# A change to a kernel

A Trainium2 kernel in raw Bass. Each change is traced through the code before it is run; then its result is given, and at the end why.

## The inputs

From the reference program:

~~~python
kernel_name = 'mk_xattn_ffn_d2_seqx_r8_b9f777'
~~~

The reference program's inputs, by name, type and shape:

~~~text
x: float32 [4, 256, 128]
ctx_1024: float32 [4, 256, 128]
L0_xattn_w_cq: float32 [128]
L0_xattn_b_cq: float32 []
L0_xattn_w_c: float32 [128]
L0_xattn_b_c: float32 []
L0_xattn_w_q: float32 [128]
L0_xattn_b_q: float32 []
L0_xattn_W_l: float32 [128, 512]
L0_xattn_b_l: float32 [128]
L0_ffn_Wg: float32 [128, 8]
L0_ffn_W1: float32 [8, 128, 256]
L0_ffn_W2: float32 [8, 128, 256]
L0_ffn_W3: float32 [8, 256, 128]
L1_xattn_W_q: float32 [128, 128]
L1_xattn_W_k: float32 [128, 128]
L1_xattn_W_v: float32 [128, 128]
L1_xattn_W_o: float32 [128, 128]
L1_xattn_b_o: float32 [128]
L1_ffn_kernel: bfloat16 [128, 128]
L1_ffn_input_scale: float32 [1]
L1_ffn_kernel_scale: float32 [1]
L1_ffn_bias: bfloat16 [128]
~~~

## The kernel

This version passes the check below. Parts that the changes do not touch are left out, as marked.

~~~python
import concourse.bass as bass
from concourse import mybir
from contextlib import ExitStack
P = 128
BATCH, SEQ = 4, 256
TOK = BATCH * SEQ
NT = TOK // P
TPB = SEQ // P
HALF = TOK // 2
TPH = NT // 2
E, HID = 8, 256
HB = HID // P
UNITS = 2 * E
HEADS, HD = 16, 8
HPG = 4
G = HEADS // HPG
QUAD = 32
SHIFT_ROW = 24
EPS = 1e-5
ATT_SCALE = HD ** -0.5
C_AQ, C_AK, C_ONE, C_IOTA, C_ID = 0, 1, 2, 3, 3 + E
N_CONST = C_ID + P
S_WCQ, S_WQ, S_WC, S_B, S_SIN, S_SK, N_SMALL = 0, 1, 2, 3, 6, 7, 8
def build(nc, x_d, ctx_d, ctxT_d, small_d, const_d, wl_d, bl_d, wg_d, w12_d, w3_d,
          wq_d, wk_d, wv_d, wo_d, bo_d, fk_d, fb_d, out_d):
    fp32, r32 = mybir.dt.float32, mybir.dt.float32r
    bf16, fp16 = mybir.dt.bfloat16, mybir.dt.float16
    i32, u32 = mybir.dt.int32, mybir.dt.uint32
# ... lines 29 to 32 left out
    with stack:
        def sb(name, shape, dt=fp32):
            return stack.enter_context(nc.sbuf_tensor(name, shape, dt))
        def sem(name):
            return stack.enter_context(nc.semaphore(name))
        def plain(ap):
            return ap.bitcast(fp32)
        const = sb("const", [P, N_CONST])
        small = sb("small", [P, N_SMALL])
        ident = const[:, C_ID:C_ID + P]
        ident16 = sb("ident16", [P, P], bf16)
        expo = sb("expo", [P, NT])
        wl = sb("wl", [P, 4, P])
        bl = sb("bl", [P, P])
# ... lines 47 to 49 left out
        w12raw = raw[:, 0:E * 2 * HID].rearrange("p (e c) -> p e c", e=E)
        w3raw = raw[:, E * 2 * HID:].rearrange("p (e c) -> p e c", e=E)
        w12 = sb("w12", [P, E, 2, 2 * HID], r32)
        w3 = sb("w3", [P, E, 2, HB * P], r32)
        w12s = sb("w12s", [P, 2, 2, 2 * HID], r32)
        wqkraw = sb("wqkraw", [P, 2, G * P])
        wqk = sb("wqk", [P, 2, 2, G * P], r32)
        wv = sb("wv", [P, P])
        wo = sb("wo", [P, P])
        bo = sb("bo", [P, P])
        fk = sb("fk", [P, P], bf16)
        fb = sb("fb", [P, P], bf16)
        xs = sb("xs", [P, NT, P])
        xn = sb("xn", [P, NT, P])
        xT = sb("xT", [P, 2, TOK], r32)
        ctx = sb("ctx", [P, NT, P])
        ctxT = sb("ctxT", [P, TOK])
        ctxTs = sb("ctxTs", [P, 2, TOK], r32)
        stats = sb("stats", [P, NT, 6])
        mv = sb("mv", [P, NT, 2])
        vpe = sb("vpe", [P, NT])
        rstd = sb("rstd", [P, NT])
# ... lines 72 to 76 left out
        ccT = sb("ccT", [P, TOK])
# ... lines 78 to 88 left out
        logit = sb("logit", [P, NT, E])
        top = sb("top", [P, NT, 8])
        topi = sb("topi", [P, NT, 8], u32)
        topf = sb("topf", [P, NT, 2])
        gap = sb("gap", [P, 4, NT])
        route = sb("route", [P, 3, NT, E])
        rw = sb("rw", [P, NT, E])
# ... lines 96 to 103 left out
        km = w12_flat[:, 0:G * HPG * SEQ].rearrange("p (g h k) -> p g h k", g=G, h=HPG)
# ... lines 105 to 109 left out
        ks = rest[:, 0:2 * SEQ].rearrange("p (u k) -> p u k", u=2)
# ... lines 111 to 117 left out
        rs = sb("rs", [P, 3])
        f16, xq = (cpT[:, n * HALF:(n + 1) * HALF].bitcast(bf16) for n in range(2))
        xqT, fovf = ctxT[:, 0:HALF].bitcast(bf16), ctxT[:, HALF:TOK].bitcast(fp16)
        vflat = vall[:, :, :].rearrange("p t d -> p (t d)")
        yb, yz = (vflat[:, n * HALF:(n + 1) * HALF].bitcast(bf16) for n in range(2))
        fv = ccT
# ... lines 124 to 141 stand in the diff
        def _(sp):
            sp.dma_start(xs[:, :, :], x_d).then_inc(S["ld_x"], 16)
            sp.dma_start(ctxT[:, :], ctxT_d).then_inc(S["ld_ctx"], 16)
            sp.dma_start(ctx[:, :, :], ctx_d).then_inc(S["ld_ctx"], 16)
            sp.dma_start(wl[:, :, :], wl_d).then_inc(S["ld_par"], 16)
            sp.dma_start(w12raw, w12_d).then_inc(S["ld_w"], 16)
            sp.dma_start(w3raw, w3_d).then_inc(S["ld_w"], 16)
            def stage(e, parity, reused):
                if reused:
# ... lines 151 to 157 stand in the diff
                stage(2 * i, 0, True)
                stage(2 * i + 1, 1, True)
            for h in range(2):
                sp.wait_ge(S["out_s"], h + 1)
                sp.dma_start(out_d[:, h * TPH:(h + 1) * TPH, :], res[:, h * TPH:(h + 1) * TPH, :])\
                    .then_inc(S["stored"], 16)
            sp.wait_ge(S["stored"], 32)
        @block.gpsimd
        def _(pool):
            pool.memset(expo[:, :], -0.5)
            pool.memset(negm[:, :, :], 0.0)
# ... lines 169 to 195 stand in the diff
                    if not first:
                        pool.wait_ge(S["y_ps"], n - 1)
                    pool.tensor_tensor(hids[:, p, 1, k, :], hid[:, k, :], plain(hids[:, p, 0, k, :]),
                                       ALU.subtract).then_inc(S["hid_lo"], 1)
            for n in range(4):
                hidden_lo(n, n % 2, n < 2)
            with pool.Fori(1, UNITS // 4) as i:
                for j in range(4):
                    hidden_lo(4 * i + j, j % 2, False)
# ... lines 205 to 222 stand in the diff
                pool.wait_ge(S["v_ev"], 2)
# ... lines 224 to 242 stand in the diff
            act.dma_start(small[:, :], small_d).then_inc(S["ld_par"], 16)
            act.dma_start(bl[:, :], bl_d).then_inc(S["ld_par"], 16)
            act.dma_start(wg[:, :], wg_d).then_inc(S["ld_par"], 16)
            for dst, src in ((wqkraw[:, 0, :], wq_d), (wqkraw[:, 1, :], wk_d), (wv[:, :], wv_d),
                             (wo[:, :], wo_d), (bo[:, :], bo_d), (fk[:, :], fk_d), (fb[:, :], fb_d)):
                act.dma_start(dst, src).then_inc(S["ld_att"], 16)
            act.wait_ge(S["ld_par"], 80)
            act.copy(ident16[:, :], ident).then_inc(S["ident16_s"], 1)
            for h in range(2):
                cols = slice(h * HALF, (h + 1) * HALF)
# ... lines 253 to 255 left out
                act.copy(cT[:, cols], bk[h][:, :]).then_inc(S["cT_ev"], 1)
            for t in range(NT):
                act.wait_ge(S["s_max"], t // TPB + 1)
# ... lines 259 to 269 stand in the diff
                act.activation(brow[:, b * SEQ:(b + 1) * SEQ], bk[b // 2][0:1, c0:c0 + SEQ], ACT.Exp,
                               bias=bnmax[:, b:b + 1], accum_out=bden[:, b:b + 1]).then_inc(S["row_exp"], 1)
            for b in range(BATCH):
                act.wait_ge(S["aT_ps"], b + 1)
                act.copy(attT[:, b, :, :], bk[2 + b][:, :]).then_inc(S["aT_ev"], 1)
            act.wait_ge(S["bcol_ps"], 1)
            act.copy(bcol[:, :], bk[7][:, 16:16 + NT]).then_inc(S["bcol_ev"], 1)
            for h in range(2):
                act.wait_ge(S["c2q_ps"], h + 1)
# ... lines 279 to 292 stand in the diff
                    if not first:
                        act.wait_ge(S["gate_s"], HB * (n - 1) + k + 1)
                    act.activation(tanhs[:, k, :], bk[2 * k][:, :], ACT.Tanh, scale=0.5).then_inc(S["tanh_s"], 1)
                for k in range(HB):
                    act.wait_ge(S["hid_s"], HB * n + k + 1)
# ... lines 298 to 305 stand in the diff
            for h in range(2):
                act.wait_ge(S["x3T_ps"], h + 1)
                act.copy(xT[:, 0, h * HALF:(h + 1) * HALF], bk[h][:, :]).then_inc(S["x3T_hi"], 1)
            def proj_hi(m, first):
                act.wait_ge(S["proj_ps"], m + 1)
                if not first:
                    act.wait_ge(S["ks_s"], m)
# ... lines 313 to 319 stand in the diff
                        act.wait_ge(S["pv_ps"], m - 1)
                    for a in range(2):
                        ins = act.activation(probs[:, g % 2, 2 * r + a, :, :],
# ... lines 323 to 328 stand in the diff
            def act_batch(b, first, last):
                for g in range(G):
                    m = G * b + g
                    if not (last and g >= 2):
                        proj_hi(m + 2, False)
# ... lines 334 to 344 stand in the diff
            act_batch(BATCH - 1, False, True)
# ... lines 346 to 370 stand in the diff
            dve.wait_ge(S["ld_par"], 80)
            dve.tensor_tensor(xs[:, :, :], xs[:, :, :], bl[:, :].unsqueeze(1).broadcast_to([P, NT, P]),
                              ALU.add).then_inc(S["bl_added"], 1)
# ... lines 374 to 387 left out
            for t in range(NT):
# ... lines 389 to 393 left out
                if t % 4 == 1:
                    h = t // 4
                    dve.wait_ge(S["row_ps"], h + 1)
                    dve.tensor_reduce(bnmax[:, 2 * h:2 * h + 2], bk[h][0:1, :].rearrange("p (b c) -> p b c", b=2),
# ... lines 398 to 408 stand in the diff
                cols = slice(h * HALF, (h + 1) * HALF)
                dve.wait_ge(S["c2q_ev"], h + 1)
                dve.tensor_tensor(ccT[:, cols], c2qT[:, cols], cT[:, cols], ALU.mult).then_inc(S["cc_ev"], 1)
# ... lines 412 to 415 left out
            dve.wait_ge(S["bl_added"], 1)
            for h in range(2):
                dve.wait_ge(S["z_ps"], h + 1)
# ... lines 419 to 461 stand in the diff
                    if not first:
# ... lines 463 to 469 stand in the diff
                    dve.tensor_tensor(hid[:, k, :], gated[:, k, :], bk[2 * k + 1][:, :], ALU.mult)\
                        .then_inc(S["hid_s"], 1)
            def accumulate(n, e, h, first):
                dve.wait_ge(S["y_ps"], n + 1)
                if not first:
                    dve.wait_ge(S["y_acc"], TPH * (n - 1))
                for t in range(TPH):
                    tile = h * TPH + t
# ... lines 478 to 494 stand in the diff
                dve.tensor_tensor(xT[:, 1, cols], bk[h][:, :], plain(xT[:, 0, cols]), ALU.subtract)\
                    .then_inc(S["x3T_lo"], 1)
            dve.wait_ge(S["ld_att"], 7 * 16)
            dve.tensor_tensor(xs[:, :, :], xs[:, :, :], bo[:, :].unsqueeze(1).broadcast_to([P, NT, P]),
                              ALU.add).then_inc(S["bo_added"], 1)
            def stacks(m, g, first):
                dve.wait_ge(S["q_hi"], m + 1)
                dve.wait_ge(S["k_hi"], m + 1)
                if not first:
                    dve.wait_ge(S["s1_ps"], 4 * (m - 3))
                    dve.wait_ge(S["qa_s"], m - 3)
# ... lines 506 to 514 stand in the diff
                    if not first:
                        dve.wait_ge(S["mT_ps"], m)
                    c0 = SHIFT_ROW + 2 * QUAD * (r % 2)
# ... lines 518 to 525 left out
                dve.tensor_tensor(qa[:, g, :], bk[7][:, 0:SEQ], plain(qs[:, g, :]), ALU.add).then_inc(S["qa_s"], 1)
# ... lines 527 to 541 left out
            def dve_batch(b, first, last):
                for g in range(G):
# ... lines 544 to 546 left out
                    more = not (last and g == G - 1)
                    if more:
# ... lines 549 to 554 stand in the diff
                    if more:
                        maxima(m + 1, (2, 3), False)
# ... lines 557 to 564 stand in the diff
            with dve.Fori(1, BATCH - 1) as b:
                dve_batch(b, False, False)
            dve_batch(BATCH - 1, False, True)
            normalise(BATCH - 1)
            add_attention(BATCH - 1, slice(NT - TPB, NT))
            dve.reciprocal(rs[:, 0:2], small[:, S_SIN:S_SIN + 2]).then_inc(S["rs_s"], 1)
# ... lines 571 to 603 stand in the diff
                dve.wait_ge(S["f_ps"], h + 1)
                dve.tensor_scalar(yb[:, cols], bk[2 + h][:, :], rs[:, 2:3], None, ALU.mult).then_inc(S["y_s"], 1)
                dve.wait_ge(S["y_s"], 2 * h + 1)
# ... lines 607 to 610 left out
                dve.tensor_tensor(res[:, tiles, :], xs[:, tiles, :], yz[:, cols].rearrange("p (t d) -> p t d", t=TPH),
                                  ALU.add).then_inc(S["out_s"], 1)
        @block.tensor
        def _(pe):
            def three(out, w, x, start, stop):
# ... lines 616 to 629 stand in the diff
                for t in range(TPB):
                    tile = b * TPB + t
# ... lines 632 to 680 left out
            for h in range(2):
                pe.wait_ge(S["cc_ev"], h + 1)
                for t in range(TPH):
# ... lines 684 to 686 left out
                    cols = slice(tile * P, (tile + 1) * P)
                    pe.matmul(out, c2qT[:, cols], wl[:, 1, :], start=True, stop=False)
                    pe.matmul(out, ccT[:, cols], wl[:, 2, :], start=False, stop=False)
# ... lines 690 to 714 stand in the diff
                    ins.then_inc(S["uv_ps"], 1)
            def down(n, e, h, first):
                pe.wait_ge(S["hid_lo"], HB * (n + 1))
                if not first:
                    pe.wait_ge(S["y_acc"], TPH * (n - 1))
                for t in range(TPH):
                    for k in range(HB):
                        rows = slice(t * P, (t + 1) * P)
                        c0 = k * P
                        pick = (lambda s: w3[:, e, s, c0:c0 + P]) if isinstance(e, int) else \
                            (lambda s: w3[:, bass.ds(e, 1), s, c0:c0 + P].rearrange("p a c -> p (a c)"))
                        ins = three(bk[4 + h][:, t * P:(t + 1) * P],
                                    (hids[:, n_parity(h), 0, k, rows], hids[:, n_parity(h), 1, k, rows]),
                                    (pick(0), pick(1)), k == 0, k == HB - 1)
# ... lines 729 to 747 stand in the diff
                if late is not None:
                    pe.wait_ge(S["ao_s"], late)
                cols = slice(b * SEQ, (b + 1) * SEQ) if isinstance(b, int) else bass.ds(SEQ * b, SEQ)
                for a, src in enumerate((xT, ctxTs)):
                    ins = three(bk[0][:, a * SEQ:(a + 1) * SEQ],
                                (wqk[:, 0, a, g * P:(g + 1) * P], wqk[:, 1, a, g * P:(g + 1) * P]),
                                (src[:, 0, cols], src[:, 1, cols]), True, True)
# ... lines 755 to 761 stand in the diff
                pe.matmul(bk[1 + r % 2][:, :], qs[:, g, t * P:(t + 1) * P],
                          km[:, g, 2 * pair:2 * pair + 2, :].rearrange("p h k -> p (h k)"),
                          start=True, stop=True).then_inc(S["s1_ps"], 1)
            def turn_maxima(m, first):
                pe.wait_ge(S["s1_max"], 4 * (m + 1))
# ... lines 767 to 869 left out
            last = G * BATCH - 1
            pe.wait_ge(S["o_ev"], last)
            outputs(last, G - 1, BATCH - 1, last + 1)
            turn_outputs(BATCH - 1)
            turn_normalised(BATCH - 1)
# ... lines 875 to 887 stand in the diff
                    tile = h * TPH + t
                    ins = pe.matmul(bk[2 + h][:, t * P:(t + 1) * P], xqT[:, tile * P:(tile + 1) * P], kq[:, :],
                                    start=True, stop=True)
                ins.then_inc(S["f_ps"], 1)
def kernel(**inputs):
# ... lines 893 to 897 left out
    def rows(v):
        return np.ascontiguousarray(np.broadcast_to(v.reshape(1, -1), (P, v.size)))
    def tiles(v):
# ... lines 901 to 905 left out
    const = np.zeros((P, N_CONST), np.float32)
# ... lines 907 to 933 left out
~~~

## The check

Each version is built for the chip and then run in the instruction-level simulator with its race detector on. The run must end, and the outputs must be finite and agree with the reference within bounds. A version can fail by a data race, a semaphore race, a deadlock, NaN or inf, wrong values, a read of memory that it has not written, or a refusal by the build. The simulator fills memory that was never written with NaN and refuses most reads of bytes that still belong to an earlier tile.

## Change 1, to the kernel above

~~~diff
--- before.py
+++ after.py
@@ -124,18 +124,20 @@
         fe = attT[:, 0:2, :, :].rearrange("p a b c -> p (a b c)")
         fq = attT[:, 2:4, :, :].rearrange("p a b c -> p (a b c)")
         kq = sb("kq", [P, P], bf16)
+        kovf = sb("kovf", [P, P], fp16)
+        kv, ke, kr = (bl[:, :], wv[:, :], wl[:, 0, :])
         res = cT[:, :].rearrange("p (t d) -> p t d", t=NT)
         bk = [stack.enter_context(nc.psum_tensor(f"bank{i}", [P, 512], fp32)) for i in range(8)]
         names = """ld_x ld_ctx ld_par ld_w ld_att stored
-          setup ident16_s v_zero km_zero km_free split12 split3 ctx_hi ctx_lo wqk_hi wqk_lo wg_hi wg_lo v_ps v_ev bl_added bo_added
+          setup ident16_s v_zero km_zero w12_hi w12_lo w3_hi w3_lo ctx_hi ctx_lo wqk_hi wqk_lo wg_hi wg_lo v_ps v_ev bl_added bo_added
           st1 ag1 ve1 rs1 ln1 st2 ag2 ve2 rs2 ln2 st3 ag3 ve3 rs3 ln3 st4 ag4 ve4 rs4 ln4
           cT_ps cT_ev cpT_ev cw_ps s_ps s_max s_exp s_rinv s_norm aT_ps aT_ev c2q_ps c2q_ev cc_ev
           bsum_s cv_s row_ps row_max row_exp row_inv bcol_ps bcol_ev q2c_ps q2c_ev w14_s z_ps z_add
           xT_ps xT_hi xT_lo logit_ps logit_ev top_s topi_s gap_s gap_exp route_s
           staged0 staged1 uv_ps tanh_s gate_s hid_s hid_hi hid_lo y_ps y_acc
-          x3T_ps x3T_hi x3T_lo proj_ps q_hi k_hi qs_s ks_s km_s s1_ps s1_max mT_ps qa_s s2_ps p_s
+          x3T_ps x3T_hi x3T_lo proj_ps q_hi k_hi qs_s ks_s km_act km_dve s1_ps s1_max mT_ps qa_s s2_ps p_s
           v_s pv_ps o_ev oT_ps den_s ao_s aoT_ps aoT_ev wo_ps x3_s
-          rs_s kq_s f_s fT_ps fT_ev f_ps y_s out_s""".split()
+          rs_s fv_s q_s ovf_s f_s xq_s fT_ps fT_ev f_ps y_s out_s""".split()
         S = {n: sem(n) for n in names}
         block = stack.enter_context(nc.Block())
         @block.sync
@@ -151,7 +153,7 @@
                     sp.wait_ge(S["uv_ps"], 2 * HB * (e - 1))
                 src = w12[:, e:e + 1, :, :] if isinstance(e, int) else w12[:, bass.ds(e, 1), :, :]
                 sp.dma_start(plain(w12s[:, parity:parity + 1, :, :]), plain(src)).then_inc(S[f"staged{parity}"], 16)
-            sp.wait_ge(S["split12"], 2 * E)
+            sp.wait_ge(S["w12_lo"], E)
             stage(0, 0, False)
             stage(1, 1, False)
             with sp.Fori(1, E // 2) as i:
@@ -169,27 +171,32 @@
             pool.memset(vones[:, :, :, :], 0.0).then_inc(S["v_zero"], 1)
             pool.wait_ge(S["v_zero"], 1)
             pool.memset(vones[:, :, :, HD:HD + 1], 1.0).then_inc(S["setup"], 1)
-            def inverse_deviation(n):
-                pool.wait_ge(S[f"ag{n}"], NT)
-                if n > 1:
-                    pool.wait_ge(S[f"rs{n - 1}"], 1)
-                pool.tensor_scalar(vpe[:, :], mv[:, :, 1], EPS, None, ALU.add).then_inc(S[f"ve{n}"], 1)
-                pool.wait_ge(S[f"ve{n}"], 1)
-                pool.tensor_tensor(rstd[:, :], vpe[:, :], expo[:, :], ALU.pow).then_inc(S[f"rs{n}"], 1)
+            def inverse_deviation(n, h):
+                tiles = slice(h * TPH, (h + 1) * TPH)
+                pool.wait_ge(S[f"ag{n}"], TPH * (h + 1))
+                pool.tensor_scalar(vpe[:, tiles], mv[:, tiles, 1], EPS, None, ALU.add).then_inc(S[f"ve{n}"], 1)
+                pool.wait_ge(S[f"ve{n}"], h + 1)
+                pool.tensor_tensor(rstd[:, tiles], vpe[:, tiles], expo[:, tiles], ALU.pow).then_inc(S[f"rs{n}"], 1)
+                pool.wait_ge(S[f"rs{n}"], h + 1)
             pool.wait_ge(S["setup"], 1)
-            inverse_deviation(1)
-            pool.wait_ge(S["ld_w"], 32)
+            for h in range(2):
+                inverse_deviation(1, h)
             for e in range(E):
-                pool.tensor_copy(w12[:, e, 0, :], w12raw[:, e, :]).then_inc(S["split12"], 1)
-                pool.wait_ge(S["split12"], 2 * e + 1)
+                pool.wait_ge(S["w12_hi"], e + 1)
                 pool.tensor_tensor(w12[:, e, 1, :], w12raw[:, e, :], plain(w12[:, e, 0, :]), ALU.subtract)\
-                    .then_inc(S["split12"], 1)
-            for e in range(E):
-                pool.tensor_copy(w3[:, e, 0, :], w3raw[:, e, :]).then_inc(S["split3"], 1)
-                pool.wait_ge(S["split3"], 2 * e + 1)
-                pool.tensor_tensor(w3[:, e, 1, :], w3raw[:, e, :], plain(w3[:, e, 0, :]), ALU.subtract)\
-                    .then_inc(S["split3"], 1)
-            inverse_deviation(2)
+                    .then_inc(S["w12_lo"], 1)
+            pool.wait_ge(S["w3_hi"], E // 2)
+            for e in range(0, E, 2):
+                pool.tensor_tensor(w3[:, e:e + 2, 1, :], w3raw[:, e:e + 2, :], plain(w3[:, e:e + 2, 0, :]),
+                                   ALU.subtract).then_inc(S["w3_lo"], 1)
+            for h in range(2):
+                inverse_deviation(2, h)
+            pool.wait_ge(S["ctx_hi"], 1)
+            pool.tensor_tensor(ctxTs[:, 1, :], ctxT[:, :], plain(ctxTs[:, 0, :]), ALU.subtract)\
+                .then_inc(S["ctx_lo"], 1)
+            pool.wait_ge(S["wqk_hi"], 1)
+            pool.tensor_tensor(wqk[:, 1, :, :], wqkraw[:, :, :], plain(wqk[:, 0, :, :]), ALU.subtract)\
+                .then_inc(S["wqk_lo"], 1)
             def hidden_lo(n, p, first):
                 for k in range(HB):
                     pool.wait_ge(S["hid_hi"], HB * n + k + 1)
@@ -205,18 +212,8 @@
             for parity in range(2):
                 pool.wait_ge(S[f"staged{parity}"], 16 * E // 2)
             pool.memset(km.bitcast(i32), 0).then_inc(S["km_zero"], 1)
-            inverse_deviation(3)
-            def masked_keys(m, g, reused):
-                pool.wait_ge(S["ks_s"], m + 1)
-                if reused:
-                    pool.wait_ge(S["s2_ps"], 2 * (m - 3))
-                pool.sem_inc(S["km_free"], 1)
-                pool.wait_ge(S["km_zero"], 1)
-                for j in range(HPG):
-                    rows = slice(QUAD * j, QUAD * (j + 1))
-                    pool.tensor_copy(km[rows, g, j, :], ks[rows, g % 2, :]).then_inc(S["km_s"], 1)
-                    pool.wait_ge(S["km_s"], HPG * m + j + 1)
-                    pool.sem_inc(S["km_free"], 1)
+            for h in range(2):
+                inverse_deviation(3, h)
             def values(b, first):
                 if not first:
                     pool.wait_ge(S["pv_ps"], G * b)
@@ -224,19 +221,11 @@
                 src = vall[:, 0:TPB, :] if first else vall[:, bass.ds(TPB * b, TPB), :]
                 pool.tensor_copy(vones[:, :, :, 0:HD], src.rearrange("p t (h d) -> p t h d", h=HEADS))\
                     .then_inc(S["v_s"], 1)
-            def pool_batch(b, first, last):
-                for g in range(G):
-                    if not (last and g >= 2):
-                        masked_keys(G * b + g + 2, (g + 2) % G, not (first and g < 2))
-                    if g == 0:
-                        values(b, first)
-            masked_keys(0, 0, False)
-            masked_keys(1, 1, False)
-            pool_batch(0, True, False)
-            with pool.Fori(1, BATCH - 1) as b:
-                pool_batch(b, False, False)
-            pool_batch(BATCH - 1, False, True)
-            inverse_deviation(4)
+            values(0, True)
+            with pool.Fori(1, BATCH) as b:
+                values(b, False)
+            for h in range(2):
+                inverse_deviation(4, h)
         @block.scalar
         def _(act):
             act.dma_start(const[:, :], const_d).then_inc(S["ld_par"], 16)
@@ -259,11 +248,10 @@
                 c0 = (t % TPB) * SEQ
                 act.activation(att[:, t, :], bk[2 + t // TPB][:, c0:c0 + SEQ], ACT.Exp,
                                bias=nmax[:, t:t + 1], accum_out=rsum[:, t:t + 1]).then_inc(S["s_exp"], 1)
-            act.wait_ge(S["ld_ctx"], 32)
-            act.copy(ctxTs[:, 0, :], ctxT[:, :]).then_inc(S["ctx_hi"], 1)
-            act.wait_ge(S["ld_att"], 7 * 16)
-            act.copy(wqk[:, 0, :, :], wqkraw[:, :, :]).then_inc(S["wqk_hi"], 1)
+            act.wait_ge(S["ld_w"], 32)
             act.copy(wgs[:, 0, :], wg[:, :]).then_inc(S["wg_hi"], 1)
+            for e in range(E):
+                act.copy(w12[:, e, 0, :], w12raw[:, e, :]).then_inc(S["w12_hi"], 1)
             for b in range(BATCH):
                 act.wait_ge(S["row_max"], b // 2 + 1)
                 c0 = (b % 2) * SEQ
@@ -279,14 +267,17 @@
                 act.copy(c2qT[:, h * HALF:(h + 1) * HALF], bk[h][:, :]).then_inc(S["c2q_ev"], 1)
             act.wait_ge(S["q2c_ps"], 1)
             act.copy(q2c[:, :], bk[7][:, 32:32 + BATCH]).then_inc(S["q2c_ev"], 1)
+            for e in range(0, E, 2):
+                act.copy(w3[:, e:e + 2, 0, :], w3raw[:, e:e + 2, :]).then_inc(S["w3_hi"], 1)
+            act.wait_ge(S["ld_att"], 7 * 16)
+            act.copy(ctxTs[:, 0, :], ctxT[:, :]).then_inc(S["ctx_hi"], 1)
+            act.copy(wqk[:, 0, :, :], wqkraw[:, :, :]).then_inc(S["wqk_hi"], 1)
             for h in range(2):
                 act.wait_ge(S["v_ps"], h + 1)
                 act.copy(vall[:, h * TPH:(h + 1) * TPH, :], bk[2 + h][:, :]).then_inc(S["v_ev"], 1)
             for h in range(2):
                 act.wait_ge(S["xT_ps"], h + 1)
-                act.copy(xT[:, 0, h * HALF:(h + 1) * HALF], bk[h][:, :]).then_inc(S["xT_hi"], 1)
-            act.wait_ge(S["gap_s"], 1)
-            act.activation(gap[:, 1, :], gap[:, 0, :], ACT.Exp).then_inc(S["gap_exp"], 1)
+                act.copy(xT[:, 0, h * HALF:(h + 1) * HALF], bk[5 + h][:, :]).then_inc(S["xT_hi"], 1)
             def hidden(n, p, first, second):
                 for k in range(HB):
                     act.wait_ge(S["uv_ps"], HB * n + k + 1)
@@ -298,8 +289,11 @@
                     if not (first or second):
                         act.wait_ge(S["y_ps"], n - 1)
                     act.copy(hids[:, p, 0, k, :], hid[:, k, :]).then_inc(S["hid_hi"], 1)
-            for n in range(4):
-                hidden(n, n % 2, n == 0, n == 1)
+            hidden(0, 0, True, False)
+            act.wait_ge(S["gap_s"], 1)
+            act.activation(gap[:, 1, :], gap[:, 0, :], ACT.Exp).then_inc(S["gap_exp"], 1)
+            for n in range(1, 4):
+                hidden(n, n % 2, False, n == 1)
             with act.Fori(1, UNITS // 4) as i:
                 for j in range(4):
                     hidden(4 * i + j, j % 2, False, False)
@@ -313,7 +307,15 @@
                 act.copy(hiQ.bitcast(r32), bk[0][:, 0:SEQ]).then_inc(S["q_hi"], 1)
                 act.activation(hiK.bitcast(r32), bk[0][:, SEQ:2 * SEQ], ACT.Identity,
                                bias=const[:, C_ONE:C_ONE + 1]).then_inc(S["k_hi"], 1)
-            def exps(m, g, first):
+            def masked_keys(m, g, first):
+                act.wait_ge(S["ks_s"], m + 1)
+                if not first:
+                    act.wait_ge(S["s2_ps"], 2 * (m - 3))
+                for j in range(1, HPG):
+                    rows = slice(QUAD * j, QUAD * (j + 1))
+                    ins = act.copy(km[rows, g, j, :], ks[rows, g % 2, :])
+                ins.then_inc(S["km_act"], 1)
+            def exps(m, g, first, between):
                 for r in range(2):
                     act.wait_ge(S["s2_ps"], 2 * m + r + 1)
                     if not first:
@@ -323,6 +325,8 @@
                                              bk[3 + 2 * r + a][:, :].rearrange("p (k q) -> p k q", k=TPB),
                                              ACT.Exp, scale=ATT_SCALE)
                     ins.then_inc(S["p_s"], 1)
+                    if r == 0:
+                        between()
             def o_copy(m, g):
                 act.wait_ge(S["pv_ps"], m + 1)
                 act.copy(os_[:, g, :], bk[7][:, SEQ:2 * SEQ]).then_inc(S["o_ev"], 1)
@@ -334,11 +338,15 @@
                     if g == 2 and not first:
                         act.wait_ge(S["aoT_ps"], b)
                         act.copy(aoT[:, :], bk[7][:, 0:SEQ]).then_inc(S["aoT_ev"], 1)
-                    exps(m, g, first and g < 2)
+                    exps(m, g, first and g < 2, lambda: None if last and g >= 2 else
+                         masked_keys(m + 2, (g + 2) % G, first and g < 2))
                     if not (first and g == 0):
                         o_copy(m - 1, (g - 1) % G)
+            act.wait_ge(S["km_zero"], 1)
             proj_hi(0, True)
+            masked_keys(0, 0, True)
             proj_hi(1, False)
+            masked_keys(1, 1, True)
             act_batch(0, True, False)
             with act.Fori(1, BATCH - 1) as b:
                 act_batch(b, False, False)
@@ -346,25 +354,43 @@
             o_copy(G * BATCH - 1, G - 1)
             act.wait_ge(S["aoT_ps"], BATCH)
             act.copy(aoT[:, :], bk[7][:, 0:SEQ]).then_inc(S["aoT_ev"], 1)
+            act.wait_ge(S["rs_s"], 2)
+            act.activation(kv, fk[:, :], ACT.Copy, scale=rs[:, 1:2]).then_inc(S["fv_s"], 1)
+            for h in range(2):
+                cols = slice(h * HALF, (h + 1) * HALF)
+                act.wait_ge(S["ln4"], TPH * (h + 1))
+                act.activation(fv[:, cols], f16[:, cols], ACT.Copy, scale=rs[:, 0:1]).then_inc(S["fv_s"], 1)
+            act.wait_ge(S["q_s"], 1)
+            act.activation(kovf[:, :], kr, ACT.Copy, scale=144.0).then_inc(S["ovf_s"], 1)
+            for h in range(2):
+                cols = slice(h * HALF, (h + 1) * HALF)
+                act.wait_ge(S["q_s"], h + 2)
+                act.activation(fovf[:, cols], fq[:, cols], ACT.Copy, scale=144.0).then_inc(S["ovf_s"], 1)
             for h in range(2):
                 act.wait_ge(S["fT_ps"], h + 1)
                 act.copy(xqT[:, h * HALF:(h + 1) * HALF], bk[h][:, 0:HALF // 2].bitcast(bf16)).then_inc(S["fT_ev"], 1)
         @block.vector
         def _(dve):
-            def norm(n, ready):
-                if n > 1:
+            def moments(n, h, ready):
+                if n > 1 and h == 0:
                     dve.wait_ge(S[f"ln{n - 1}"], NT)
-                for t in range(NT):
+                for t in range(h * TPH, (h + 1) * TPH):
                     ready(t)
                     dve.bn_stats(stats[:, t, :], xs[:, t, :]).then_inc(S[f"st{n}"], 1)
-                for t in range(NT):
+                for t in range(h * TPH, (h + 1) * TPH):
                     dve.wait_ge(S[f"st{n}"], t + 1)
                     dve.bn_aggr(mv[:, t, :], stats[:, t, :]).then_inc(S[f"ag{n}"], 1)
-                dve.wait_ge(S[f"ag{n}"], NT)
-                dve.wait_ge(S[f"rs{n}"], 1)
-                for t in range(NT):
-                    dve.tensor_scalar(xn[:, t, :], xs[:, t, :], mv[:, t, 0:1], rstd[:, t:t + 1],
+            def scaled(n, h, out=xn):
+                dve.wait_ge(S[f"ag{n}"], TPH * (h + 1))
+                dve.wait_ge(S[f"rs{n}"], h + 1)
+                for t in range(h * TPH, (h + 1) * TPH):
+                    dve.tensor_scalar(out[:, t, :], xs[:, t, :], mv[:, t, 0:1], rstd[:, t:t + 1],
                                       ALU.subtract, ALU.mult).then_inc(S[f"ln{n}"], 1)
+            def norm(n, ready):
+                for h in range(2):
+                    moments(n, h, ready)
+                for h in range(2):
+                    scaled(n, h)
             dve.wait_ge(S["ld_x"], 16)
             norm(1, lambda t: None)
             dve.wait_ge(S["ln1"], NT)
@@ -398,11 +424,6 @@
                                       AX.X, ALU.max, negate=True).then_inc(S["row_max"], 1)
             dve.wait_ge(S["row_exp"], BATCH)
             dve.reciprocal(bden[:, BATCH:2 * BATCH], bden[:, 0:BATCH]).then_inc(S["row_inv"], 1)
-            dve.wait_ge(S["ctx_hi"], 1)
-            dve.tensor_tensor(ctxTs[:, 1, :], ctxT[:, :], plain(ctxTs[:, 0, :]), ALU.subtract).then_inc(S["ctx_lo"], 1)
-            dve.wait_ge(S["wqk_hi"], 1)
-            dve.tensor_tensor(wqk[:, 1, :, :], wqkraw[:, :, :], plain(wqk[:, 0, :, :]), ALU.subtract)\
-                .then_inc(S["wqk_lo"], 1)
             dve.wait_ge(S["wg_hi"], 1)
             dve.tensor_tensor(wgs[:, 1, :], wg[:, :], plain(wgs[:, 0, :]), ALU.subtract).then_inc(S["wg_lo"], 1)
             for h in range(2):
@@ -419,43 +440,46 @@
                 dve.tensor_tensor(xs[:, h * TPH:(h + 1) * TPH, :], xs[:, h * TPH:(h + 1) * TPH, :],
                                   bk[4 + h][:, :].rearrange("p (t d) -> p t d", t=TPH), ALU.add)\
                     .then_inc(S["z_add"], 1)
-            norm(2, lambda t: dve.wait_ge(S["z_add"], t // TPH + 1))
+                moments(2, h, lambda t: dve.wait_ge(S["z_add"], h + 1))
+            for h in range(2):
+                scaled(2, h)
             for h in range(2):
                 cols = slice(h * HALF, (h + 1) * HALF)
                 dve.wait_ge(S["xT_hi"], h + 1)
-                dve.tensor_tensor(xT[:, 1, cols], bk[h][:, :], plain(xT[:, 0, cols]), ALU.subtract)\
+                dve.tensor_tensor(xT[:, 1, cols], bk[5 + h][:, :], plain(xT[:, 0, cols]), ALU.subtract)\
                     .then_inc(S["xT_lo"], 1)
-            dve.wait_ge(S["logit_ps"], 1)
-            dve.tensor_copy(logit[:, :, :], bk[7][:, 0:NT * E].rearrange("p (t e) -> p t e", t=NT))\
-                .then_inc(S["logit_ev"], 1)
-            dve.wait_ge(S["logit_ev"], 1)
-            for t in range(NT):
-                dve.max(top[:, t, :], logit[:, t, :]).then_inc(S["top_s"], 1)
-            for t in range(NT):
-                dve.wait_ge(S["top_s"], t + 1)
-                dve.max_index(topi[:, t, :], top[:, t, :], logit[:, t, :]).then_inc(S["topi_s"], 1)
-            dve.wait_ge(S["top_s"], NT)
-            dve.tensor_tensor(gap[:, 0, :], top[:, :, 1], top[:, :, 0], ALU.subtract).then_inc(S["gap_s"], 1)
-            dve.wait_ge(S["topi_s"], NT)
-            dve.tensor_copy(topf[:, :, :], topi[:, :, 0:2]).then_inc(S["route_s"], 1)
-            dve.wait_ge(S["gap_exp"], 1)
-            dve.tensor_scalar(gap[:, 2, :], gap[:, 1, :], 1.0, 2.0, ALU.add, ALU.mult).then_inc(S["route_s"], 1)
-            dve.wait_ge(S["route_s"], 2)
-            dve.reciprocal(gap[:, 2, :], gap[:, 2, :]).then_inc(S["route_s"], 1)
-            dve.wait_ge(S["route_s"], 3)
-            dve.tensor_tensor(gap[:, 3, :], gap[:, 1, :], gap[:, 2, :], ALU.mult).then_inc(S["route_s"], 1)
-            iota = const[:, C_IOTA:C_IOTA + E].unsqueeze(1).broadcast_to([P, NT, E])
-            for r in range(2):
-                dve.wait_ge(S["route_s"], 4)
-                dve.tensor_tensor(route[:, r, :, :], iota, topf[:, :, r:r + 1].broadcast_to([P, NT, E]),
-                                  ALU.is_equal).then_inc(S["route_s"], 1)
-            for r in range(2):
-                dve.wait_ge(S["route_s"], 5 + r)
-                dve.tensor_tensor(route[:, r, :, :], route[:, r, :, :],
-                                  gap[:, 2 + r, :].unsqueeze(2).broadcast_to([P, NT, E]), ALU.mult)\
-                    .then_inc(S["route_s"], 1)
-            dve.wait_ge(S["route_s"], 8)
-            dve.tensor_tensor(rw[:, :, :], route[:, 0, :, :], route[:, 1, :, :], ALU.add).then_inc(S["route_s"], 1)
+            def routing():
+                dve.wait_ge(S["logit_ps"], 1)
+                dve.tensor_copy(logit[:, :, :], bk[7][:, 0:NT * E].rearrange("p (t e) -> p t e", t=NT))\
+                    .then_inc(S["logit_ev"], 1)
+                dve.wait_ge(S["logit_ev"], 1)
+                for t in range(NT):
+                    dve.max(top[:, t, :], logit[:, t, :]).then_inc(S["top_s"], 1)
+                for t in range(NT):
+                    dve.wait_ge(S["top_s"], t + 1)
+                    dve.max_index(topi[:, t, :], top[:, t, :], logit[:, t, :]).then_inc(S["topi_s"], 1)
+                dve.wait_ge(S["top_s"], NT)
+                dve.tensor_tensor(gap[:, 0, :], top[:, :, 1], top[:, :, 0], ALU.subtract).then_inc(S["gap_s"], 1)
+                dve.wait_ge(S["topi_s"], NT)
+                dve.tensor_copy(topf[:, :, :], topi[:, :, 0:2]).then_inc(S["route_s"], 1)
+                dve.wait_ge(S["gap_exp"], 1)
+                dve.tensor_scalar(gap[:, 2, :], gap[:, 1, :], 1.0, 2.0, ALU.add, ALU.mult).then_inc(S["route_s"], 1)
+                dve.wait_ge(S["route_s"], 2)
+                dve.reciprocal(gap[:, 2, :], gap[:, 2, :]).then_inc(S["route_s"], 1)
+                dve.wait_ge(S["route_s"], 3)
+                dve.tensor_tensor(gap[:, 3, :], gap[:, 1, :], gap[:, 2, :], ALU.mult).then_inc(S["route_s"], 1)
+                iota = const[:, C_IOTA:C_IOTA + E].unsqueeze(1).broadcast_to([P, NT, E])
+                for r in range(2):
+                    dve.wait_ge(S["route_s"], 4)
+                    dve.tensor_tensor(route[:, r, :, :], iota, topf[:, :, r:r + 1].broadcast_to([P, NT, E]),
+                                      ALU.is_equal).then_inc(S["route_s"], 1)
+                for r in range(2):
+                    dve.wait_ge(S["route_s"], 5 + r)
+                    dve.tensor_tensor(route[:, r, :, :], route[:, r, :, :],
+                                      gap[:, 2 + r, :].unsqueeze(2).broadcast_to([P, NT, E]), ALU.mult)\
+                        .then_inc(S["route_s"], 1)
+                dve.wait_ge(S["route_s"], 8)
+                dve.tensor_tensor(rw[:, :, :], route[:, 0, :, :], route[:, 1, :, :], ALU.add).then_inc(S["route_s"], 1)
             def hidden(n, first):
                 for k in range(HB):
                     dve.wait_ge(S["tanh_s"], HB * n + k + 1)
@@ -463,7 +487,6 @@
                         dve.wait_ge(S["hid_s"], HB * (n - 1) + k + 1)
                     dve.scalar_tensor_tensor(gated[:, k, :], tanhs[:, k, :], 1.0, bk[2 * k][:, :],
                                              ALU.add, ALU.mult).then_inc(S["gate_s"], 1)
-                for k in range(HB):
                     dve.wait_ge(S["gate_s"], HB * n + k + 1)
                     if not first:
                         dve.wait_ge(S["hid_lo"], HB * (n - 1) + k + 1)
@@ -478,17 +501,23 @@
                     weight = rw[:, tile, e:e + 1] if isinstance(e, int) else rw[:, tile, bass.ds(e, 1)]
                     dve.scalar_tensor_tensor(xs[:, tile, :], bk[4 + h][:, t * P:(t + 1) * P], weight,
                                              xs[:, tile, :], ALU.mult, ALU.add).then_inc(S["y_acc"], 1)
+            hidden(0, True)
+            routing()
+            hidden(1, False)
             dve.wait_ge(S["route_s"], 9)
-            for n in range(4):
-                hidden(n, n == 0)
-                if n:
-                    accumulate(n - 1, (n - 1) // 2, (n - 1) % 2, n < 3)
+            for n in range(2, 4):
+                hidden(n, False)
+                accumulate(n - 2, (n - 2) // 2, n % 2, True)
             with dve.Fori(1, UNITS // 4) as i:
                 for j in range(4):
                     hidden(4 * i + j, False)
-                    accumulate(4 * i + j - 1, 2 * i + (j - 1) // 2, (j - 1) % 2, False)
+                    accumulate(4 * i + j - 2, 2 * i + j // 2 - 1, j % 2, False)
+            accumulate(UNITS - 2, E - 1, 0, False)
+            moments(3, 0, lambda t: dve.wait_ge(S["y_acc"], TPH * (UNITS - 2) + t + 1))
             accumulate(UNITS - 1, E - 1, 1, False)
-            norm(3, lambda t: dve.wait_ge(S["y_acc"], TPH * UNITS - (TPH if t < TPH else 0) - (TPH - 1) + t % TPH))
+            moments(3, 1, lambda t: dve.wait_ge(S["y_acc"], TPH * (UNITS - 2) + t + 1))
+            for h in range(2):
+                scaled(3, h)
             for h in range(2):
                 cols = slice(h * HALF, (h + 1) * HALF)
                 dve.wait_ge(S["x3T_hi"], h + 1)
@@ -506,9 +535,15 @@
                 dve.scalar_tensor_tensor(qs[:, g, :], hiQ, const[:, C_AQ:C_AQ + 1],
                                          bk[0][:, 0:SEQ], ALU.mult, ALU.add).then_inc(S["qs_s"], 1)
                 if not first or g >= 2:
-                    dve.wait_ge(S["km_s"], HPG * (m - 1))
+                    dve.wait_ge(S["km_act"], m - 1)
+                    dve.wait_ge(S["km_dve"], m - 1)
                 dve.scalar_tensor_tensor(ks[:, g % 2, :], hiK, const[:, C_AK:C_AK + 1],
                                          bk[0][:, SEQ:2 * SEQ], ALU.mult, ALU.add).then_inc(S["ks_s"], 1)
+            def first_keys(m, g, first):
+                dve.wait_ge(S["ks_s"], m + 1)
+                if not first:
+                    dve.wait_ge(S["s2_ps"], 2 * (m - 3))
+                dve.tensor_copy(km[0:QUAD, g, 0, :], ks[0:QUAD, g % 2, :]).then_inc(S["km_dve"], 1)
             def maxima(m, pieces, first):
                 for r in pieces:
                     dve.wait_ge(S["s1_ps"], 4 * m + r + 1)
@@ -549,6 +584,7 @@
                         maxima(m + 1, (0, 1), False)
                     if not (last and g >= 2):
                         stacks(m + 2, (g + 2) % G, first and g < 2)
+                        first_keys(m + 2, (g + 2) % G, first and g < 2)
                     if g == 3 and not first:
                         tiles = bass.ds(TPB * (b - 1), TPB) if not last else slice(TPB * (b - 1), TPB * b)
                         add_attention(b - 1, tiles)
@@ -557,8 +593,10 @@
                         shifted(m + 1, (g + 1) % G, first and g < 3)
             dve.wait_ge(S["bo_added"], 1)
             dve.wait_ge(S["setup"], 1)
-            stacks(0, 0, True)
-            stacks(1, 1, True)
+            dve.wait_ge(S["km_zero"], 1)
+            for m in range(2):
+                stacks(m, m, True)
+                first_keys(m, m, True)
             maxima(0, range(4), True)
             shifted(0, 0, True)
             dve_batch(0, True, False)
@@ -571,33 +609,29 @@
             dve.tensor_tensor(rs[:, 2:3], small[:, S_SIN:S_SIN + 1], small[:, S_SK:S_SK + 1], ALU.mult)\
                 .then_inc(S["rs_s"], 1)
             dve.wait_ge(S["rs_s"], 2)
-            def to_e4m3(dst, src, inverse, v, e, q, ovf, count, base):
-                def then(ins):
-                    count[0] += 1
-                    ins.then_inc(S[base], 1)
-                    dve.wait_ge(S[base], count[0])
-                then(dve.tensor_scalar(v, src, inverse, None, ALU.mult))
-                then(dve.tensor_scalar(e.bitcast(i32), v.bitcast(i32), 0x7F800000, None, ALU.bitwise_and))
-                then(dve.tensor_scalar(e, e, 2.0 ** -6, 1.5 * 2.0 ** 20, ALU.max, ALU.mult))
-                then(dve.tensor_tensor(q, v, e, ALU.add))
-                then(dve.tensor_tensor(q, q, e, ALU.subtract))
-                then(dve.tensor_scalar(ovf, q, 144.0, None, ALU.mult))
-                then(dve.tensor_tensor(ovf, ovf, ovf, ALU.subtract))
-                then(dve.tensor_tensor(dst, q, ovf, ALU.add))
-            kc = [0]
-            to_e4m3(kq[:, :], fk[:, :], rs[:, 1:2], ccT[:, 0:P], ccT[:, P:2 * P], ccT[:, 2 * P:3 * P],
-                    fovf[:, 0:P], kc, "kq_s")
-            norm(4, lambda t: dve.wait_ge(S["x3_s"], t // TPB + 1))
-            fc = [0]
-            dve.wait_ge(S["ln4"], NT)
-            flat = xn[:, :, :].rearrange("p t d -> p (t d)")
+            def to_e4m3(dst, v, e, q, ovf, scaled_s, step, base, q_s, ovf_s, h):
+                dve.wait_ge(S[scaled_s], h + 1)
+                dve.tensor_scalar(e.bitcast(i32), v.bitcast(i32), 0x7F800000, None, ALU.bitwise_and)\
+                    .then_inc(S[step], 1)
+                dve.wait_ge(S[step], base + 1)
+                dve.tensor_scalar(e, e, 2.0 ** -6, 1.5 * 2.0 ** 20, ALU.max, ALU.mult).then_inc(S[step], 1)
+                dve.wait_ge(S[step], base + 2)
+                dve.tensor_tensor(q, v, e, ALU.add).then_inc(S[step], 1)
+                dve.wait_ge(S[step], base + 3)
+                dve.tensor_tensor(q, q, e, ALU.subtract).then_inc(S[q_s], 1)
+                dve.wait_ge(S[q_s], h + 1)
+                dve.wait_ge(S[ovf_s], h + 1)
+                dve.scalar_tensor_tensor(dst, ovf, 0.0, q, ALU.mult, ALU.add).then_inc(S["xq_s"], 1)
+            for h in range(2):
+                moments(4, h, lambda t: dve.wait_ge(S["x3_s"], t // TPB + 1))
+            for h in range(2):
+                scaled(4, h, f16.rearrange("p (t d) -> p t d", t=NT))
+            to_e4m3(kq[:, :], kv, ke, kr, kovf[:, :],
+                    "fv_s", "f_s", 0, "q_s", "ovf_s", 0)
             for h in range(2):
                 cols = slice(h * HALF, (h + 1) * HALF)
-                dve.tensor_copy(f16[:, cols], flat[:, cols]).then_inc(S["f_s"], 1)
-                fc[0] += 1
-                dve.wait_ge(S["f_s"], fc[0])
-                to_e4m3(xq[:, cols], f16[:, cols], rs[:, 0:1], fv[:, cols], fe[:, cols], fq[:, cols],
-                        fovf[:, cols], fc, "f_s")
+                to_e4m3(xq[:, cols], fv[:, cols], fe[:, cols], fq[:, cols], fovf[:, cols],
+                        "fv_s", "f_s", 3 * (h + 1), "q_s", "ovf_s", h + 1)
             for h in range(2):
                 cols = slice(h * HALF, (h + 1) * HALF)
                 tiles = slice(h * TPH, (h + 1) * TPH)
@@ -616,14 +650,14 @@
                 pe.matmul(out, w[0], x[0], start=start, stop=False)
                 pe.matmul(out, w[0], x[1], start=False, stop=False)
                 return pe.matmul(out, w[1], x[0], start=False, stop=stop)
-            def turn(ln, out):
+            def turn(ln, out, banks):
                 for h in range(2):
                     for t in range(TPH):
                         pe.wait_ge(S[ln], h * TPH + t + 1)
-                        ins = pe.transpose(bk[h][:, t * P:(t + 1) * P], xn[:, h * TPH + t, :], ident)
+                        ins = pe.transpose(bk[banks[h]][:, t * P:(t + 1) * P], xn[:, h * TPH + t, :], ident)
                     ins.then_inc(S[out], 1)
             pe.wait_ge(S["ld_par"], 80)
-            turn("ln1", "cT_ps")
+            turn("ln1", "cT_ps", (0, 1))
             pe.wait_ge(S["ld_ctx"], 32)
             for b in range(BATCH):
                 pe.wait_ge(S["cpT_ev"], b // 2 + 1)
@@ -690,25 +724,23 @@
                     pe.wait_ge(S["w14_s"], b + 1)
                     ins = pe.matmul(out, cT[:, cols], w14[:, b, :], start=False, stop=True)
                 ins.then_inc(S["z_ps"], 1)
-            turn("ln2", "xT_ps")
-            pe.wait_ge(S["wg_lo"], 1)
-            for h in range(2):
-                pe.wait_ge(S["xT_lo"], h + 1)
-                for t in range(TPH):
-                    tile = h * TPH + t
+            turn("ln2", "xT_ps", (5, 6))
+            def logits():
+                pe.wait_ge(S["wg_lo"], 1)
+                for tile in range(NT):
                     cols = slice(tile * P, (tile + 1) * P)
                     ins = three(bk[7][:, tile * E:(tile + 1) * E], (xT[:, 0, cols], xT[:, 1, cols]),
                                 (wgs[:, 0, :], wgs[:, 1, :]), True, True)
-            ins.then_inc(S["logit_ps"], 1)
+                ins.then_inc(S["logit_ps"], 1)
             def up(n, pair, parity, h, first):
                 if h == 0:
                     pe.wait_ge(S[f"staged{parity}"], 16 * pair + 16)
                 cols = slice(h * HALF, (h + 1) * HALF)
                 x = (xT[:, 0, cols], xT[:, 1, cols])
                 for k in range(HB):
-                    if not first:
-                        pe.wait_ge(S["hid_s"], HB * (n - 1) + k + 1)
-                    for w in range(2):
+                    for w, used in enumerate(("gate_s", "hid_s")):
+                        if not first:
+                            pe.wait_ge(S[used], HB * (n - 1) + k + 1)
                         c0 = w * HID + k * P
                         ins = three(bk[2 * k + w][:, :], (w12s[:, parity, 0, c0:c0 + P], w12s[:, parity, 1, c0:c0 + P]),
                                     x, True, True)
@@ -729,19 +761,23 @@
                 ins.then_inc(S["y_ps"], 1)
             def n_parity(h):
                 return h
-            pe.wait_ge(S["xT_lo"], 2)
+            pe.wait_ge(S["xT_lo"], 1)
             pe.wait_ge(S["v_ev"], 2)
             up(0, 0, 0, 0, True)
-            pe.wait_ge(S["split3"], 2 * E)
-            for n in range(3):
-                up(n + 1, (n + 1) // 4, (n + 1) // 2 % 2, (n + 1) % 2, False)
-                down(n, n // 2, n % 2, n < 2)
+            pe.wait_ge(S["xT_lo"], 2)
+            logits()
+            up(1, 0, 0, 1, False)
+            pe.wait_ge(S["w3_lo"], E // 2)
+            for n in range(2, 4):
+                up(n, 0, 1, n % 2, False)
+                down(n - 2, 0, n % 2, True)
             with pe.Fori(1, UNITS // 4) as i:
                 for j in range(4):
                     up(4 * i + j, i, j // 2, j % 2, False)
-                    down(4 * i + j - 1, 2 * i + (j - 1) // 2, (j - 1) % 2, False)
+                    down(4 * i + j - 2, 2 * i + j // 2 - 1, j % 2, False)
+            down(UNITS - 2, E - 1, 0, False)
             down(UNITS - 1, E - 1, 1, False)
-            turn("ln3", "x3T_ps")
+            turn("ln3", "x3T_ps", (0, 1))
             def project(m, g, b, first, late):
                 if not first:
                     pe.wait_ge(S["ks_s"], m)
@@ -755,7 +791,8 @@
                 ins.then_inc(S["proj_ps"], 1)
             def scores(m, g, r, first):
                 pe.wait_ge(S["qs_s"], m + 1)
-                pe.wait_ge(S["km_s"], HPG * (m + 1))
+                pe.wait_ge(S["km_act"], m + 1)
+                pe.wait_ge(S["km_dve"], m + 1)
                 if not (first and r < 2):
                     pe.wait_ge(S["s1_max"], 4 * m + r - 1)
                 t, pair = r // 2, r % 2
@@ -875,13 +912,12 @@
             output_layer(BATCH - 1)
             pe.wait_ge(S["ident16_s"], 1)
             for h in range(2):
-                pe.wait_ge(S["f_s"], 9 * (h + 1))
+                pe.wait_ge(S["xq_s"], h + 2)
                 for t in range(TPH):
                     tile = h * TPH + t
                     ins = pe.transpose(bk[h][:, t * P // 2:(t + 1) * P // 2].bitcast(bf16),
                                        xq[:, tile * P:(tile + 1) * P], ident16[:, :])
                 ins.then_inc(S["fT_ps"], 1)
-            pe.wait_ge(S["kq_s"], 8)
             for h in range(2):
                 pe.wait_ge(S["fT_ev"], h + 1)
                 for t in range(TPH):
~~~

### Trace

1. Hunks in order.
   - New tile `kovf`; views `kv, ke, kr` on `bl`, `wv`, `wl[:,0]`. Semaphores `split12/split3/km_s/km_free/kq_s` go; `w12_hi/lo`, `w3_hi/lo`, `km_act`, `km_dve`, `fv_s`, `q_s`, `ovf_s`, `xq_s` arrive.
   - SP's gate becomes `w12_lo >= E`.
   - Pool: norms by halves, only the low parts of the weights, plus `ctx_lo` and `wqk_lo`; it loses `masked_keys`.
   - ACT: high parts of the weights, `masked_keys` for j=1..3 inside `exps`, scalings for the last layer, xT from banks 5,6.
   - DVE: `moments`/`scaled`, routing after `hidden(0)`, accumulate two units late, `first_keys`, a shorter `to_e4m3`.
   - PE: xT in banks 5,6, logits after `up(0)`, `down` two units late, `up` waiting on `gate_s` and `hid_s` separately, new final waits.

2. Weight split. ACT waits `ld_w` 32, then writes `w12[:, e, 0]` with `w12_hi` e+1; Pool waits for that before `w12_lo`. SP needs `w12_lo` 8, which covers both parts. For w3, ACT makes 4 copies over e=0,2,4,6; Pool waits `w3_hi` 4; PE waits `w3_lo` 4 = E//2. Closed.

3. ACT's copy of `ctxT` lost its `ld_ctx` wait. Is the load still ordered? ACT has passed `s_max`; DVE raises that from scores PE computes after `pe.wait_ge(S["ld_ctx"], 32)`. The order is transitive. `ld_att` 112 covers `wqkraw`. Pool's low parts wait for `ctx_hi` and `wqk_hi`. The consumers' waits on `ctx_lo`/`wqk_lo` are in lines left out, and the counts stay 1.

4. Norm halves. Pool's `ag` wait is 4 then 8; `ve` 1, 2; `rs` 1, 2. `scaled(n,h)` waits `rs` h+1 and `ag` 4(h+1). `moments(n,0)` waits `ln{n-1}` 8, so `mv` and `rstd` are no longer read by the old norm. In norm 2, `moments(2,h)` waits `z_add` h+1 in the z loop. For norm 3, tile t in 0..3 waits 56+t+1, which is unit 14's increment for it; t in 4..7 waits 61..64, unit 15's. Exact.

5. Banks 5 and 6. z uses banks 4,5. `turn("ln2", ..., (5, 6))` runs after `ln2`, which follows DVE's waits on `z_add`, so bank 5 is free. Bank 6's earlier uses, if any, are in left-out lines. `down(1)` writes bank 5 after PE's `xT_lo` 2, when both readers of xT have finished. `up(0)` uses only half 0, and `xT_lo` 1 implies its high part. Banks 0,1 were drained before `cc_ev`; banks 2,3 are held by `v_ev` 2. Logits in bank 7 use all columns after `xT_lo` 2.

6. Can routing block? PE: `up(0)`, logits, `up(1)`. DVE: `hidden(0)`, routing, `hidden(1)`. ACT: `hidden(0)`, `gap_exp`, `hidden(1)`. Routing needs `logit_ps`, which needs no result of unit 1, and `gap_exp`, which needs unit 0's `hid_s`, issued before routing, and `gap_s`, which routing raises before it waits for `gap_exp`. No cycle.

7. Two-unit lag. Loop trip i=1: j=0 gives n=2, e=2+0-1=1, h=0; j=3 gives n=5, e=2, h=1. At i=3, j=3, n=13, e=6; then 14 and 15 with e=7. All equal n//2 and n%2.
   `down(n)` waits `y_acc` 4(n-1), unit n-2's drain of that bank. ACT rewrites `hids[p]` for n after `y_ps` n-1, that is `down(n-2)`, which PE issues after `up(n)` without needing unit n's hidden result. DVE's hid(n) waits for `hid_lo` of n-1; Pool there waits `y_ps` n-2, which is `down(n-3)`, issued before `up(n)`. `accumulate(n-2)` follows `hidden(n)` and waits `y_ps` n-1. No loop closes.
   Bank 2k is released by `gate_s`: tanh precedes gate, and hid reads 2k+1, released by `hid_s`. Rightly split. `rw` is guarded by `route_s` 9.

8. Masked keys. ACT waits `km_zero`, DVE too. For m, ACT increments `km_act` on the last of three copies; ACT's queue is FIFO and the completion increment rides on the engine instruction, as the Trainium skill's PSUM page asks. PE needs `km_act` and `km_dve` m+1. `stacks(m)` reuses slot g%2 after both reach m-1, covering m-2. Overwriting `km[g]` waits `s2_ps` 2(m-3), unit m-4's last score. Starts 32, 64, 96 with 32 rows are whole quadrants.

9. Does `masked_keys(m+2)` between the two exps block? It needs `ks_s` m+3 from DVE's `stacks(m+2)`, which follows `maxima(m+1,(0,1))`, needing PE's scores of m+1. A cycle appears if PE needs p_s of (m, r=1) before them. PE's loop is left out, but its tail runs `outputs(last...)` after the loop, and ACT copies o of m-1 in step m, so outputs lag one step and need only exps of m-1. The printed lines show no cycle. At the start: proj 0, `stacks(0)`, keys 0, proj 1 with `ks_s` 1, `stacks(1)`, keys 1; it advances.

10. Pool `values(b)` still waits `pv_ps` 4b; b=1..3 from the Fori matches. `inverse_deviation(4)` follows and waits `ag4`.

11. Last layer. `fv_s` 1 is kv, 2 and 3 the halves after `ln4` 4, 8. DVE: k waits `fv_s` 1, `f_s` 1..3, `q_s` 1, `ovf_s` 1; h=0 base 3, h=1 base 6, `q_s`/`ovf_s` 2, 3. ACT waits `q_s` 1, 2, 3 in the same order. PE waits `xq_s` 2, 3, and 2 implies kq. ACT issues all `fv` before waiting on `q_s`, and DVE finishes both `scaled(4)` first, so no deadlock.
   Old contents: `bl` was last read by DVE before `bl_added`; `wl` by the matmuls before `z_ps`; `wv` before `v_ev`. All are ordered ahead. `f16` is 8×128 bf16 and is written straight from the norm, the same rounding as before. `ovf * 0 + q` gives q when ovf is finite; 144·448 = 64512 fits fp16.
   A `Copy` with a `[P,1]` scale: the ScalarE page gives scale as a pointer operand. The operands are SBUF and legal.

12. Each new semaphore is raised by one engine, and space grows by 256 bytes per partition. The riskiest new access is ACT's write of `km` between the exps, closed by `ks_s`, `s2_ps` and `km_act`, with the PE order unseen. No fault followed from the printed lines, so a pass is expected; a deadlock there or a hidden bank 6 conflict remains as the doubt.

Verdict before the run: it passes the check (chance of passing: 77 in 100).

### Result

The version passed the check.

## Why change 1 passed

A near version failed with a data race:

~~~text
PsumBankConflict: PSUM bank conflict (core 0): PE WRITE(bank1) and the earlier Activation READ(bank1) both use PSUM bank 1, partitions 0-31, and nothing orders them: the earlier instruction is Activation instruction #55 and engine PE is only synchronized with Activation instructions through #54.
Prior Instruction I-367 : ACT TensorCopy wait:S[xT_ps]>=2 out=[dt.float32r@xT_set+512:[[2048, 128], [1, 512]]] in=[dt.float32@bank1_set:[[512, 128], [1, 512]]]  update:S[xT_hi]++1
[cut]
~~~

From that version to this one:

~~~diff
--- before.py
+++ after.py
@@ -278,5 +278,5 @@
             for h in range(2):
                 act.wait_ge(S["xT_ps"], h + 1)
-                act.copy(xT[:, 0, h * HALF:(h + 1) * HALF], bk[h][:, :]).then_inc(S["xT_hi"], 1)
+                act.copy(xT[:, 0, h * HALF:(h + 1) * HALF], bk[5 + h][:, :]).then_inc(S["xT_hi"], 1)
             def hidden(n, p, first, second):
                 for k in range(HB):
@@ -447,5 +447,5 @@
                 cols = slice(h * HALF, (h + 1) * HALF)
                 dve.wait_ge(S["xT_hi"], h + 1)
-                dve.tensor_tensor(xT[:, 1, cols], bk[h][:, :], plain(xT[:, 0, cols]), ALU.subtract)\
+                dve.tensor_tensor(xT[:, 1, cols], bk[5 + h][:, :], plain(xT[:, 0, cols]), ALU.subtract)\
                     .then_inc(S["xT_lo"], 1)
             def routing():
@@ -651,12 +651,12 @@
                 pe.matmul(out, w[0], x[1], start=False, stop=False)
                 return pe.matmul(out, w[1], x[0], start=False, stop=stop)
-            def turn(ln, out):
+            def turn(ln, out, banks):
                 for h in range(2):
                     for t in range(TPH):
                         pe.wait_ge(S[ln], h * TPH + t + 1)
-                        ins = pe.transpose(bk[h][:, t * P:(t + 1) * P], xn[:, h * TPH + t, :], ident)
+                        ins = pe.transpose(bk[banks[h]][:, t * P:(t + 1) * P], xn[:, h * TPH + t, :], ident)
                     ins.then_inc(S[out], 1)
             pe.wait_ge(S["ld_par"], 80)
-            turn("ln1", "cT_ps")
+            turn("ln1", "cT_ps", (0, 1))
             pe.wait_ge(S["ld_ctx"], 32)
             for b in range(BATCH):
@@ -725,5 +725,5 @@
                     ins = pe.matmul(out, cT[:, cols], w14[:, b, :], start=False, stop=True)
                 ins.then_inc(S["z_ps"], 1)
-            turn("ln2", "xT_ps")
+            turn("ln2", "xT_ps", (5, 6))
             def logits():
                 pe.wait_ge(S["wg_lo"], 1)
@@ -778,5 +778,5 @@
             down(UNITS - 2, E - 1, 0, False)
             down(UNITS - 1, E - 1, 1, False)
-            turn("ln3", "x3T_ps")
+            turn("ln3", "x3T_ps", (0, 1))
             def project(m, g, b, first, late):
                 if not first:
~~~

The easiest place to break is the earlier start of unit 0. PE now waits only `pe.wait_ge(S["xT_lo"], 1)` before `up(0, 0, 0, 0, True)`, where the earlier passing kernel waited for 2. `up(0)` writes `bk[2 * k + w]`, banks 0 to 3, while half 1 of xT may still be unread.

Here half 1 lies in bank 6: `turn("ln2", "xT_ps", (5, 6))`, with ACT and DVE both reading `bk[5 + h]`. `up(0)` touches neither bank. Bank 5 is next written by `down(1)`, after `pe.wait_ge(S["xT_lo"], 2)`, and the later printed attention use of bank 6 follows that wait too.

The near version kept xT in `bk[h]`, so half 1 sat in bank 1. Its message names the ACT copy waiting `xT_ps` >= 2, writing `xT_set+512` from bank 1, as unordered with a PE write of bank 1. That write is likely `up(0)` with k=0, w=1. PE was synchronized through ACT #54, likely the half-0 copy; the blamed one is #55.

The message supplies the deciding rule: two engines on one bank and the same partitions need an order. The Trainium skill's PSUM page agrees and says such a collision on trn2 raises an error and spoils reads. The near version on a chip: not run.

The trace in hindsight. Step 5 decided it: it followed banks 5 and 6 and noted that `down(1)` comes after `xT_lo` 2. It did not say that half 1 in bank 1 would collide with `up(0)` under the weaker wait, and step 12 named the `km` write as riskiest instead.



Steps 3, 5, 9 and 11 rested partly on left-out lines: the score matmuls, any earlier uses of bank 6, PE's attention loop, and the last readers of `wv` and `wl[:, 0, :]`. For this build and simulator run, the pass settles the two doubts of step 12, the deadlock and the bank 6 conflict.

To carry over. When a PE wait is lowered from both halves to the first, list every PSUM bank the released matmuls write, and check that none still holds the other half for ACT or DVE to read.
